# A change to a kernel

A Trainium2 kernel in raw Bass. Each change is traced through the code before it is run; then its result is given, and at the end why.

## The inputs

The reference program's inputs, by name, type and shape:

~~~text
x: float32 [64, 32, 512]
ctx_1024: float32 [64, 257, 512]
mask_Bx1x1xS2_fk0: float32 [64, 1, 1, 257]
L0_xattn_Wq: float32 [512, 512]
L0_xattn_bq: float32 [512]
L0_xattn_Wk: float32 [512, 512]
L0_xattn_bk: float32 [512]
L0_xattn_Wv: float32 [512, 512]
L0_xattn_bv: float32 [512]
L0_xattn_Wo: float32 [512, 512]
L0_xattn_bo: float32 [512]
L0_attn_in_proj_w: float32 [512, 2048]
L0_attn_conv_w: float32 [1024, 1, 4]
L0_attn_conv_b: float32 [1024]
L0_attn_x_proj_w: float32 [1024, 33]
L0_attn_dt_w: float32 [1024]
L0_attn_dt_b: float32 [1024]
L0_attn_A_log: float32 [1024, 16]
L0_attn_D: float32 [1024]
L0_attn_out_proj_w: float32 [1024, 512]
L0_ffn_w1: float32 [2048, 512]
L0_ffn_b1: float32 [2048]
L0_ffn_w2: float32 [512, 2048]
L0_ffn_b2: float32 [512]
~~~

## The kernel

This version passes the check below. Parts that the changes do not touch are left out, as marked.

~~~python
from contextlib import ExitStack
import concourse.bass as bass
import numpy as np
from concourse import mybir
P = 128
ALU = mybir.AluOpType
ACT = mybir.ActivationFunctionType
AX = mybir.AxisListType
F32 = mybir.dt.float32
BF16 = mybir.dt.bfloat16
RMAX = bass.bass_isa.ReduceOp.max
B, S, D = 64, 32, 512
KEYS = 257
H, DEPTH = 16, 32
DI, NS, TAPS = 1024, 16, 4
FF = 2048
DC, IC, FC = D // P, DI // P, FF // P
BT = P // S
NT = B // BT
# ... lines 20 to 28 left out
def wait(engine, semaphore, value):
    if isinstance(value, int) and value <= 0:
        return
    engine.wait_ge(semaphore, value)
def perceiver_kernel(nc, x, ctx_kv, mask, Wq, bq, Wk, bk, Wv, bv, Wo, bo, Win, conv_w, conv_b, Wx,
# ... lines 34 to 44 left out
    with ExitStack() as ctx:
        def sem(name):
            return ctx.enter_context(nc.semaphore(name))
        bank = [ctx.enter_context(nc.psum_tensor(f"bank{i}", [P, 512], F32)) for i in range(8)]
        def keep(name, shape, dt=F32):
            return ctx.enter_context(nc.sbuf_tensor(name, shape, dt))
        idf = keep("idf", [P, P])
# ... lines 52 to 57 left out
        def sb(name, shape, dt=F32):
            taken[0] += -(-4 * int(np.prod(shape[1:])) // 32) * 32
            return first.enter_context(nc.sbuf_tensor(name, shape, dt))
        wq_sb = sb("wq_sb", [P, DC, D])
        wk_sb = sb("wk_sb", [P, DC, D])
        wv_sb = sb("wv_sb", [P, DC, D])
# ... lines 64 to 69 left out
        convw = sb("convw", [P, IC, TAPS])
        chan = sb("chan", [P, 4, IC])
        A_sb = sb("A_sb", [P, IC, NS])
        consts = sb("consts", [P, 4])
        x1 = sb("x1", [P, D])
# ... lines 75 to 77 left out
        xs = sb("xs", [P, IC, P])
        zs = sb("zs", [P, IC, P])
        dt = sb("dt", [P, IC, P])
        u = sb("u", [P, IC, P])
        bcd = sb("bcd", [2 * NS + 1, P])
        before_rows = taken[0]
        BC = sb("BC", [P, 2 * NS + 1, P])
        x2 = sb("x2", [P, D])
# ... lines 86 to 92 stand in the diff
        lastT = sb("lastT", [P, DC, B])
        KT = sb("KT", [P, DC, KEYS + 1])
        V = sb("V", [P, 2, D])
        maskb = sb("maskb", [P, KEYS])
        maskn = sb("maskn", [P, KEYS])
        Pr = sb("Pr", [P, DC, KEYS])
        PT = sb("PT", [P, 2, DC, P])
        Q = sb("Q", [P, HC, P])
        oT = sb("oT", [P, DC, P])
        soft = sb("soft", [P, 3, DC])
# ... lines 103 to 116 stand in the diff
        staging.enter_context(nc.sbuf_tensor("under", [P, before_mamba // 4], F32))
        wstage = [staging.enter_context(nc.sbuf_tensor("wstage0", [P, WORDS], F32))]
        staging.enter_context(nc.sbuf_tensor("between", [P, (before_rows - before_mamba) // 4 - WORDS], F32))
        wstage.append(staging.enter_context(nc.sbuf_tensor("wstage1", [P, WORDS], F32)))
        staging.close()
        second = ExitStack()
        def sc(name, shape, dt=F32):
            return second.enter_context(nc.sbuf_tensor(name, shape, dt))
# ... lines 125 to 128 left out
        w2qT = sc("w2qT", [P, FC, D], BF16)
        second.close()
        third = ExitStack()
        def sd(name, shape, dt=F32):
            return third.enter_context(nc.sbuf_tensor(name, shape, dt))
# ... lines 134 to 155 left out
        last_rows = sem("last_rows")
# ... lines 157 to 163 left out
        bias_stored = sem("bias_stored")
# ... lines 165 to 189 left out
        xnT_psum = sem("xnT_psum")
# ... lines 191 to 196 left out
        xn2T_psum = sem("xn2T_psum")
# ... lines 198 to 209 left out
        bc_loaded = [sem("b_loaded"), sem("c_loaded")]
        dt_step = sem("dt_step")
        dt_act = sem("dt_act")
# ... lines 213 to 218 stand in the diff
        y_ready = sem("y_ready")
        out_psum = sem("out_psum")
# ... lines 221 to 224 left out
        xn3T_psum = sem("xn3T_psum")
# ... lines 226 to 231 left out
        wq_stored = [sem(f"wq_stored{i}") for i in range(4)]
# ... lines 233 to 252 left out
        fmax_step = sem("fmax_step")
        o_ready = sem("o_ready")
# ... lines 255 to 265 stand in the diff
                        (3, "w"): ((3, 0), (3, 1)), (3, "e"): ((4, 0), (4, 1))}
        def schedule(part, engine):
# ... lines 268 to 281 left out
            def interval(ta, tm, to, more):
                here, front, back = ta is not None, tm is not None, to is not None
                for b in range(BT):
# ... lines 285 to 347 left out
                    if b == 2 and front:
                        part.mamba_softplus(tm)
                        part.mamba_gate(tm, keys)
# ... lines 351 to 353 left out
                    if b == 0 and front:
                        part.mamba_taps(tm)
                    if b == 1 and front:
                        part.mamba_silu(tm)
                        if not here:
                            part.weights_transpose(1)
                    place("p")
                    if b == 2 and front:
                        part.rows_load(tm, 1)
                    if following:
                        part.kv_values(g + 1, 0)
                    place("c")
                    if b == 0 and front:
                        part.mamba_conv(tm)
                    if b == 2 and back:
                        part.mamba_gated(to)
                    if b == 2 and front:
                        part.mamba_dt(tm)
                    if here:
                        part.weigh_values(g, ta, b)
                    if b == 2 and here and not front:
                        part.bias_table()
                    place("w")
                    if b == 2 and front:
                        part.mamba_skip(tm)
                    if b == 2 and back:
                        part.mamba_out(to)
                    if following:
# ... lines 382 to 384 left out
                    if b == 2 and front:
                        part.gate_silu(tm)
# ... lines 387 to 392 stand in the diff
                    place("e")
                    if b == 3 and front:
                        part.mamba_keep(tm)
                    if b == 3 and back:
                        part.out_transpose(to, keys)
# ... lines 398 to 401 left out
            interval(2, 1, 0, True)
            with engine.Fori(3, NT - 1) as t:
# ... lines 404 to 410 stand in the diff
            def weights_prepare(self, b, name): pass
            def weights_load(self): pass
            def weights_transpose(self, i): pass
            def kv_transpose(self, g, rows): pass
            def kv_keys(self, g, b, ta, tm, to, more): pass
# ... lines 416 to 448 left out
            def mamba_dt(self, t): pass
            def mamba_skip(self, t): pass
            def decays(self, t, halves): pass
            def scans(self, t, steps): pass
            def mamba_gated(self, t): pass
# ... lines 454 to 458 left out
            def ffn_prefetch(self): pass
# ... lines 460 to 468 left out
        def weight_piece(w, i):
            if i < 2:
                return w[0][FF // 2 * i:FF // 2 * (i + 1), :].rearrange("(i p) d -> p i d", p=P)
            return w[1][D // 2 * (i - 2):D // 2 * (i - 1), :].rearrange("(j p) f -> p j f", p=P)
        def weight_rows(tile, i):
            return tile.rearrange("p (a b) -> p a b", b=D if i < 2 else FF)
        def grouped(w, c):
# ... lines 476 to 481 stand in the diff
        @block.sync
        def _(sp):
# ... lines 484 to 490 stand in the diff
                for i, v in enumerate((bq, bk)):
                    for m in range(DC):
# ... lines 493 to 495 left out
            class Loads(Part):
                def load_context(self, g):
                    wait(sp, ctxT_psum, 2 * g)
                    sp.dma_start(ctx_sb[:], ctx_kv[g, 0:KF, :].rearrange("(h p) d -> p h d", p=P)
# ... lines 500 to 502 left out
                def bias_table(self):
                    sp.wait_ge(bias_ready, 1)
                    sp.dma_start(bias_dram, bias_rows).then_inc(bias_stored, 16)
                    sp.wait_ge(bias_stored, 16)
# ... lines 507 to 518 left out
                def load_x(self, t):
                    wait(sp, xbo_ready, t)
                    wait(sp, ln_done[0], t)
                    sp.dma_start(x_sb[:], x_rows[tile_rows(t), :]).then_inc(x_loaded, 16)
                    if isinstance(t, int) and t == 0:
                        rest_of_setup()
                def mamba_bcd(self, t, keys):
                    for i in range(2):
                        wait(sp, bc_loaded[i], 16 * t)
# ... lines 528 to 530 left out
                    sp.wait_ge(bcd_stored, 16 * (t + 1))
                    apart(sp)
                    wait(sp, dt_step, 10 * t)
# ... lines 534 to 540 stand in the diff
                def out_sum(self, t):
                    sp.wait_ge(x2_ready, t + 1)
                    apart(sp)
                    sp.dma_start(x2_dram[tile_rows(t), :], x2[:]).then_inc(x2_stored, 16)
                def out_transpose(self, t, keys):
                    sp.wait_ge(xn3T_copied, t + 1)
                    apart(sp)
# ... lines 548 to 553 left out
                    if b == BT - 1 and name == "e":
                        store_weight_piece(3)
# ... lines 556 to 561 stand in the diff
                    sp.wait_ge(x1_ready, NT)
                    for i in range(4):
                        sp.wait_ge(wq_stored[i], 16)
# ... lines 565 to 573 left out
            def store_weight_piece(i):
                sp.wait_ge(w_quantised, 2 * (i + 1))
                sp.dma_start(weight_piece((w1q_dram, w2q_dram), i), weight_rows(hb_words, i)).then_inc(wq_stored[i], 16)
# ... lines 577 to 616 left out
        @block.tensor
        def _(pe):
# ... lines 619 to 630 stand in the diff
            pe.wait_ge(last_vT_ready, 1)
            class Products(Part):
                def kv_transpose(self, g, rows):
                    wait(pe, v_copied, 2 * g)
                    wait(pe, xnT_copied, 1 if isinstance(g, int) and g == 1 else rows)
                    pe.wait_ge(ctx_loaded, 16 * (g + 1))
                    for i in range(2):
                        for c in (2 * i, 2 * i + 1):
                            for h in range(2):
                                at = (c % 2) * KF + h * P
                                last = pe.transpose(bank[i][:, at:at + P], ctx_sb[:, h, c * P:(c + 1) * P], idf[:])
                        last.then_inc(ctxT_psum, 1)
                def kv_keys(self, g, b, ta, tm, to, more):
                    wait(pe, k_copied, DC * g)
                    for j in range(2):
                        if b == 0 and j == 0 and to is not None:
                            wait(pe, xn3T_copied, to)
                        if b == 0 and j == 1:
                            wait(pe, x1_ready, ta)
                        if b == 1 and tm is not None:
                            pe.wait_ge(xpad_ready, 2 * tm + j + 1)
                        if b == 2 and j == 0 and tm is not None:
                            pe.wait_ge(bcd_copied, tm + 1)
                        if b == 3 and tm is not None:
                            pe.wait_ge(zs_ready, 2 * tm + j + 1)
# ... lines 656 to 671 left out
                def scores(self, g, t, b, to):
# ... lines 673 to 680 left out
                    if b == 3 and to is not None:
                        pe.wait_ge(x2_ready, to + 1)
                    apart(pe)
                    for j in range(HC):
                        for m in range(DC):
                            rows = slice(m * DEPTH, (m + 1) * DEPTH)
# ... lines 687 to 705 left out
                def bias_table(self):
                    pe.wait_ge(wo_loaded, 16)
                    for m in range(DC):
                        last = pe.matmul(bank[5][0:B, :], last_vT[:, m, :], wo_sb[:, m, :], start=(m == 0),
# ... lines 710 to 716 left out
                    last.then_inc(wo_psum, 1)
                def q_transpose(self, t):
# ... lines 719 to 725 stand in the diff
                        pe.wait_ge(k_copied, DC)
                        pe.wait_ge(wq_scaled, DC + 1)
                    if not (isinstance(t, int) and t < 2):
# ... lines 729 to 735 left out
                def mamba_transpose(self, t, keys):
                    if isinstance(t, int) and t == 0:
                        pe.wait_ge(w_loaded, 16 * OTHER_DMAS)
                    pe.wait_ge(ln_done[1], t + 1)
                    wait(pe, k_copied, keys - DC // 2)
# ... lines 741 to 747 stand in the diff
                        for c in range(DC):
                            n = (4 * q + e) * P
# ... lines 750 to 773 left out
                def mamba_out(self, t):
# ... lines 775 to 777 left out
                    for c in range(IC):
                        last = pe.matmul(bank[5][:], zs[:, c, :], wout_sb[:, c, :], start=(c == 0), stop=(c == IC - 1))
# ... lines 780 to 792 left out
                def out_transpose(self, t, keys):
                    pe.wait_ge(ln_done[2], t + 1)
# ... lines 795 to 801 stand in the diff
            with pe.Fori(0, NT * P // TB) as i:
                pe.wait_ge(xq_step, 2 * i + 2)
# ... lines 804 to 818 left out
        def _(act):
# ... lines 820 to 823 left out
            class Functions(Part):
# ... lines 825 to 839 left out
                def keys_copy(self, g, j):
                    wait(act, qk_psum, DC * g)
                    act.wait_ge(k_psum, 2 * g + j + 1)
                    for m in (2 * j, 2 * j + 1):
                        act.activation(KT[:, m, 0:KF], bank[6 + j][:, (m % 2) * KF:(m % 2 + 1) * KF],
                                       ACT.Identity, bias=bqkv[:, 1, m:m + 1]).then_inc(k_copied, 1)
# ... lines 846 to 849 left out
                def ln_q(self, t):
                    if isinstance(t, int) and t == 0:
                        act.wait_ge(early_loaded, 16 * EARLY_DMAS)
                        act.activation(A_sb[:], A_sb[:], ACT.Exp).then_inc(setup_act, 1)
                def q_transpose(self, t):
                    act.wait_ge(xnT_psum, t + 1)
                    wait(act, q_psum, t)
                    act.copy(xnT[:].rearrange("p c q -> p (c q)"), bank[0][:]).then_inc(xnT_copied, 1)
                def softmax(self, g):
                    for m in range(DC):
# ... lines 860 to 878 stand in the diff
                    for j in range(HC):
                        last = act.activation(Q[:, j, :], bank[7][:, j * P:(j + 1) * P], ACT.Identity,
# ... lines 881 to 886 left out
                def weigh_values(self, g, t, b):
# ... lines 888 to 890 left out
                    for j in range(HC):
                        rows = slice(j * DEPTH, (j + 1) * DEPTH)
                        act.copy(oT[rows, :, b * S:(b + 1) * S],
# ... lines 894 to 900 left out
                def mamba_transpose(self, t, keys):
                    if isinstance(t, int) and t == 0:
                        act.wait_ge(w_loaded, 16 * OTHER_DMAS)
                    act.wait_ge(xn2T_psum, t + 1)
# ... lines 905 to 912 left out
                def mamba_taps(self, t):
                    if isinstance(t, int) and t == 0:
                        act.wait_ge(w_quantised, 8)
                    wait(act, u_ready, 2 * t)
                    wait(act, bcd_psum, t)
                    act.wait_ge(xpad_ready, 2 * t + 2)
                    for c in range(IC):
                        act.activation(xs[:, c, :].rearrange("p (b s) -> p b s", s=S),
                                       xpad[:, c * BT:(c + 1) * BT, TAPS - 1:], ACT.Identity,
                                       scale=convw[:, c, TAPS - 1:TAPS], bias=chan[:, 0, c:c + 1]
                                       ).then_inc(tap_done, 1)
                def mamba_silu(self, t):
                    act.wait_ge(conv_done, (TAPS - 1) * IC * (t + 1))
                    act.activation(xs[:], xs[:], ACT.Silu).then_inc(xs_ready, 1)
                    act.preload_act_table_set("natural_log_exp_and_others")
                def mamba_bcd(self, t, keys):
                    act.wait_ge(bcd_psum, t + 1)
                    wait(act, bcd_stored, 16 * t)
                    act.copy(bcd[:], bank[6][0:2 * NS + 1, 0:P]).then_inc(bcd_copied, 1)
# ... lines 932 to 938 left out
                def mamba_softplus(self, t):
# ... lines 940 to 942 left out
                    act.activation(soft_tmp, soft_tmp, ACT.Exp, scale=-1.0).then_inc(dt_act, 1)
                    act.wait_ge(dt_act, 4 * t + 2)
                    for half in (slice(0, IC // 2), slice(IC // 2, IC)):
                        act.activation(soft_tmp[:, half, :], soft_tmp[:, half, :], ACT.Ln, bias=1.0).then_inc(dt_act, 1)
                def mamba_skip(self, t):
                    wait(act, y_ready, t)
                    act.wait_ge(xs_ready, t + 1)
                    for c in range(IC):
                        last = act.mul(xD[:, c, :], xs[:, c, :], chan[:, 3, c:c + 1])
                    last.then_inc(xsD_ready, 1)
                def decays(self, t, halves):
                    first = isinstance(t, int) and t == 0
                    for c, half in halves:
# ... lines 956 to 964 stand in the diff
                                dt[:, c, :].rearrange("p (b s) -> p b s", s=S)[:, :, 1:],
                                ACT.Exp, scale=A_sb[:, c, n:n + 1])
                        if half == 1:
                            last.then_inc(dA_ready, 1)
                def out_transpose(self, t, keys):
                    act.wait_ge(xn3T_psum, t + 1)
                    if not (isinstance(t, int) and t == 0):
# ... lines 972 to 979 left out
            with act.Fori(0, NT * P // TB) as i:
                for f in range(FC):
                    act.wait_ge(h_psum, FC * i + f + 1)
                    act.activation(h_sb[:, f, bass.ds(i * TB, TB)], bank[f % 8][:], ACT.Relu,
                                   scale=fs[:, 5, f:f + 1], bias=fs[:, 7, f:f + 1]).then_inc(h_ready, 1)
            act.wait_ge(f_scaled, 2)
            act.wait_ge(h_ready, 8 + FC * (NT * P // TB))
            with act.Fori(0, NT // 2) as i:
                for r in range(2):
                    blk = h_sb[:, :, tile_rows(2 * i + r)]
                    act.activation(blk, blk, ACT.Identity, scale=fg[:, 6:7], bias=fg[:, 7:8]).then_inc(hr_step, 1)
        @block.gpsimd
        def _(pool):
# ... lines 993 to 995 left out
            def rstd(i, t):
# ... lines 997 to 999 left out
                pool.tensor_scalar(stats[:, i, 8:9], stats[:, i, 7:8], LN_EPS, None, ALU.add).then_inc(ln_rstd[i], 1)
                pool.wait_ge(ln_rstd[i], 3 * t + 1)
                pool.tensor_tensor(stats[:, i, 9:10], stats[:, i, 8:9], consts[:, 0:1], ALU.pow).then_inc(ln_rstd[i], 1)
# ... lines 1003 to 1006 left out
            class Side(Part):
                def kv_keys(self, g, b, ta, tm, to, more):
                    wait(pool, scored, DC * g)
                    pool.wait_ge(mask_loaded, 16 * (g + 1))
                    apart(pool)
                    pool.tensor_scalar(maskn[:], maskb[:], -NEG, 1.0, ALU.mult, ALU.mult).then_inc(mask_scaled, 1)
                def ln_q(self, t):
                    rstd(0, t)
                def residual(self, t):
                    pool.wait_ge(x_loaded, 16 * (t + 1))
                    wait(pool, x1_ready, t)
                    if isinstance(t, int) and t == 0:
                        pool.tensor_copy(xbo[:], x_sb[:]).then_inc(xbo_ready, 1)
                    else:
                        pool.wait_ge(bias_loaded, 16 * BT * (t + 1))
                        apart(pool)
# ... lines 1023 to 1028 stand in the diff
                    pool.memset(xpad[:, :, 0:TAPS - 1], 0.0).then_inc(xpad_zeroed, 1)
                def out_norm(self, t):
                    rstd(2, t)
                    pool.wait_ge(ln_rstd[2], 3 * t + 3)
                    wait(pool, max_step, 2 * t)
                    apart(pool)
# ... lines 1035 to 1040 stand in the diff
                    apart(pool)
                    pool.tensor_copy(x2[:], x1[:]).then_inc(x1_kept, 1)
            schedule(Side(), pool)
# ... lines 1044 to 1048 left out
            with pool.Fori(0, NT // 4) as i:
                for q in range(4):
                    pool.wait_ge(x2_loaded[q], 16 * (i + 1))
                    pool.tensor_tensor(x2r[:, q, :], x2r[:, q, :], brow, ALU.add).then_inc(xb_ready, 1)
        @block.vector
# ... lines 1054 to 1060 stand in the diff
            dve.wait_ge(kv_loaded, 16 * KV_DMAS)
            dve.tensor_copy(KT[:, :, KF:KEYS], bqkv[:, 1, :].unsqueeze(2)).then_inc(kcol_ready, 1)
            dve.wait_ge(last_psum, 1)
            dve.tensor_tensor(last_vT, bank[2][:, 0:DC * B].rearrange("p (m b) -> p m b", b=B),
                              bqkv[:, 2, :].unsqueeze(2).broadcast_to([P, DC, B]), ALU.add).then_inc(last_vT_ready, 1)
            def layernorm_statistics(i, t, rows):
                dve.bn_stats(stats[:, i, 0:6], rows).then_inc(ln_stat[i], 1)
                wait(dve, ln_rstd[i], 3 * t)
                dve.wait_ge(ln_stat[i], 2 * t + 1)
                apart(dve)
                dve.bn_aggr(stats[:, i, 6:8], stats[:, i, 0:6]).then_inc(ln_stat[i], 1)
            steps = [0]
            def step(instruction):
                steps[0] += 1
                instruction.then_inc(fstep, 1)
                dve.wait_ge(fstep, steps[0])
            class Elementwise(Part):
# ... lines 1078 to 1094 left out
                def weights_scale(self, i):
# ... lines 1096 to 1100 left out
                    rows = weight_rows(wstage[i % 2][:], i)
                    for k in range(n):
                        at = n * (i % 2) + k
                        dve.tensor_scalar(rows[:, k, :], rows[:, k, :], fs[:, row + 1, at:at + 1], ROUND,
                                          ALU.mult, ALU.add).then_inc(w_scaled, 1)
                def weights_round(self, i, half):
                    if half == 0:
                        dve.wait_ge(w_scaled, (FC // 2, FC, FC + DC // 2, FC + DC)[i])
                        if i > 0:
                            dve.wait_ge(wq_stored[i - 1], 16)
# ... lines 1111 to 1118 left out
                def ln_q_rows(self, t):
                    if isinstance(t, int) and t == 0:
# ... lines 1121 to 1124 left out
                        dve.tensor_scalar(bqkv[:, 0, :], bqkv[:, 0, :], -QSCALE, None, ALU.mult).then_inc(wq_scaled, 1)
                        dve.wait_ge(wq_scaled, DC + 1)
                        dve.wait_ge(setup_act, 1)
                        dve.tensor_scalar(A_sb[:], A_sb[:], -1.0, None, ALU.mult).then_inc(setup_own, 1)
                        dve.wait_ge(setup_own, 2)
                def score_pass(self, g, m):
                    dve.wait_ge(qk_psum, DC * g + m + 1)
                    apart(dve)
                    dve.tensor_tensor_reduce(Pr[:, m, :], bank[2 + m][:, 0:KEYS], maskn[:], 1.0, HIGHEST,
                                             ALU.add, ALU.min, soft[:, 0, m:m + 1]).then_inc(scored, 1)
# ... lines 1135 to 1143 left out
                def x1_write(self, t):
# ... lines 1145 to 1148 left out
                    if isinstance(t, int) and t == 0:
                        dve.tensor_tensor(x1[:], bank[7][:], xbo[:], ALU.add).then_inc(x1_part, 1)
                        dve.wait_ge(x1_part, 1)
                        dve.wait_ge(bias_loaded, 16 * BT)
                        dve.tensor_tensor(x1[:], x1[:], bo_sb[:], ALU.add).then_inc(x1_ready, 1)
                    else:
                        dve.tensor_tensor(x1[:], bank[7][:], xbo[:], ALU.add).then_inc(x1_ready, 1)
                def bias_table(self):
                    dve.wait_ge(bias_psum, 1)
                    dve.wait_ge(early_loaded, 16 * EARLY_DMAS)
                    dve.tensor_tensor(bias_rows, bank[5][0:B, :], bo_sb[0:B, :], ALU.add).then_inc(bias_ready, 1)
                def mamba_norm(self, t):
                    dve.wait_ge(x1_ready, t + 1)
                    if isinstance(t, int) and t == 0:
                        dve.wait_ge(bias_stored, 16)
                        dve.wait_ge(w_loaded, 16 * OTHER_DMAS)
                    layernorm_statistics(1, t, x1[:])
                def mamba_conv(self, t):
                    dve.wait_ge(xpad_zeroed, t + 1)
                    for half in range(2):
                        for k in range(1, TAPS):
                            for c in range(4 * half, 4 * half + 4):
# ... lines 1171 to 1173 left out
                                if k == 1:
                                    dve.wait_ge(tap_done, IC * t + c + 1)
                                else:
                                    dve.wait_ge(conv_done, (TAPS - 1) * (IC * t + 4 * half) + 4 * (k - 2) + c % 4 + 1)
                                dve.scalar_tensor_tensor(acc, src, tap, acc, ALU.mult, ALU.add).then_inc(conv_done, 1)
                def mamba_steps(self, t):
                    dve.wait_ge(dtrow_loaded, 16 * (t + 1))
                    wait(dve, dA_ready, IC * t)
                    for c in range(IC):
                        dve.tensor_scalar(dt[:, c, :], BC[:, 2 * NS, :], chan[:, 1, c:c + 1], chan[:, 2, c:c + 1],
                                          ALU.mult, ALU.add).then_inc(dt_step, 1)
                def mamba_dt(self, t):
                    for i, half in enumerate((slice(0, IC // 2), slice(IC // 2, IC))):
                        dve.wait_ge(dt_act, 4 * t + 3 + i)
                        dve.scalar_tensor_tensor(dt[:, half, :], dt[:, half, :], 0.0, soft_tmp[:, half, :],
                                                 ALU.max, ALU.add).then_inc(dt_step, 1)
                    for i, half in enumerate((slice(0, IC // 2), slice(IC // 2, IC))):
                        dve.wait_ge(dt_step, 10 * t + 9 + i)
# ... lines 1192 to 1228 stand in the diff
                    dve.wait_ge(xsD_ready, t + 1)
                    dve.tensor_tensor(u[:], u[:], xD[:], ALU.add).then_inc(y_step, 1)
                    dve.wait_ge(y_step, t + 1)
                    dve.wait_ge(zs_ready, 2 * (t + 1))
                    dve.tensor_tensor(zs[:], u[:], zs[:], ALU.mult).then_inc(y_ready, 1)
                def out_sum(self, t):
# ... lines 1235 to 1237 left out
                    apart(dve)
                    dve.tensor_tensor_reduce(x2[:], bank[5][:], x2[:], 1.0, LOWEST, ALU.add, ALU.max,
                                             stats[:, 2, 11:12]).then_inc(x2_ready, 1)
                def out_norm(self, t):
                    dve.wait_ge(x2_ready, t + 1)
                    layernorm_statistics(2, t, x2[:])
# ... lines 1244 to 1256 left out
            dve.tensor_tensor(fs[:, 7, :], fs[:, 7, :], fs[:, 5, :], ALU.mult).then_inc(f_scaled, 1)
            def quantise_block(i):
                dve.wait_ge(xb_loaded, 16 * (i + 1))
                dve.tensor_scalar(xblk[:], xblk[:], fg[:, 2:3], ROUND, ALU.mult, ALU.add).then_inc(xq_step, 1)
# ... lines 1261 to 1285 left out
            def result_rows(j, q, stored):
# ... lines 1287 to 1289 left out
                dve.tensor_tensor(orow[:, r, :], bank[r][:], srow, ALU.mult).then_inc(row_step, 1)
                dve.wait_ge(row_step, j + 3)
                dve.wait_ge(xb_ready, j + 1)
                dve.tensor_tensor(orow[:, r, :], orow[:, r, :], x2r[:, q, :], ALU.add).then_inc(o_ready, 1)
# ... lines 1294 to 1296 left out
            dve.tensor_scalar(srow, srow, fg[:, 5:6], None, ALU.mult).then_inc(row_prep, 1)
# ... lines 1298 to 1300 left out
            dve.tensor_tensor(brow, brow, orow[:, 0, :], ALU.mult).then_inc(row_prep, 1)
            dve.wait_ge(row_prep, 3)
            dve.tensor_scalar(brow, brow, ROUND, ROUND, ALU.add, ALU.subtract).then_inc(row_prep, 1)
            dve.wait_ge(row_prep, 4)
            dve.tensor_tensor(brow, brow, srow, ALU.mult).then_inc(row_prep, 1)
# ... lines 1306 to 1320 left out
def kernel(**inputs):
# ... lines 1322 to 1330 left out
    for name, a in given:
        arrays[f"in_{name}_dram"] = a
        args.append(nc.dram_tensor(f"in_{name}_dram", a.shape, _mybir.dt.from_np(a.dtype), kind="ExternalInput").ap())
    args.append(nc.dram_tensor("out_0_dram", (B, S, D), _mybir.dt.float32, kind="ExternalOutput").ap())
# ... lines 1335 to 1337 left out
~~~

## The check

Each version is built for the chip and then run in the instruction-level simulator with its race detector on. The run must end, and the outputs must be finite and agree with the reference within bounds. A version can fail by a data race, a semaphore race, a deadlock, NaN or inf, wrong values, a read of memory that it has not written, or a refusal by the build. The simulator fills memory that was never written with NaN and refuses most reads of bytes that still belong to an earlier tile. The race detector takes semaphore waits and drains, with what follows from them, as order. Queue order serves between TensorE's matmuls and transposes, except in the row-tile case below; on another engine it does not order a compute instruction's write after an earlier compute instruction's read, whatever the distance. It also counts as data races, when nothing orders them, two engines on one PSUM bank and 32-partition quadrant, reads included; two matmuls from different row tiles of one tiling mode into one bank and quadrant; and two Pool instructions in which different Q7 cores both read or both write the same 16 partitions, the cores being counted from each operand's start partition. A wait on an engine's compute instruction covers its earlier compute instructions. Most reads of SBUF or PSUM bytes last written under another tensor's name are refused, padding included.

## Change 1, to the kernel above

~~~diff
--- before.py
+++ after.py
@@ -86,7 +86,7 @@
         xpad_flat = sb("xpad", [P, IC * BT * (S + TAPS - 1)])
         xD = sb("xD", [P, IC, P])
         stats = sb("stats", [P, 3, 12])
-        ln_out = sb("ln_out", [P, 3, D])
+        ln_out = sb("ln_out", [P, D])
         before_attention = taken[0]
         ctx_sb = sb("ctx_sb", [P, 2, D])
         ctxT = sb("ctxT", [P, DC, KF])
@@ -103,14 +103,13 @@
         x_sb = sb("x_sb", [P, D])
         xbo = sb("xbo", [P, D])
         xnT = sb("xnT", [P, DC, P])
-        sb("apart", [P, 800])
         dA = sb("dA", [P, 2, NS * BT, S])
-        hb = sb("hb", [P, NS, P])
+        hb = sb("hb", [P, 2, NS, P])
         xpad = xpad_flat[:].rearrange("p (e s) -> p e s", s=S + TAPS - 1)
         soft_tmp = xpad_flat[:, 0:IC * P].rearrange("p (c q) -> p c q", q=P)
-        last_vT = ln_out[:, 2, 0:DC * B].rearrange("p (m b) -> p m b", b=B)
-        bias_rows = ln_out[0:B, 1, :]
-        hb_words = hb[:].rearrange("p n q -> p (n q)").bitcast(BF16)
+        last_vT = x1[:, 0:DC * B].rearrange("p (m b) -> p m b", b=B)
+        bias_rows = x2[0:B, :]
+        hb_words = hb[:, 0].rearrange("p n q -> p (n q)").bitcast(BF16)
         first.close()
         staging = ExitStack()
         WORDS = 4 * IC * P
@@ -213,6 +212,7 @@
         u_ready = sem("u_ready")
         dA_ready = sem("dA_ready")
         scan_step = sem("scan_step")
+        hb_added = sem("hb_added")
         sum_step = sem("sum_step")
         xsD_ready = sem("xsD_ready")
         y_step = sem("y_step")
@@ -255,11 +255,16 @@
         x2_loaded = [sem(f"x2_loaded{q}") for q in range(4)]
         out_stored = [sem("out_stored0"), sem("out_stored1")]
         block = ctx.enter_context(nc.Block())
-        FINISH = {(0, "a"): range(14, 15), (0, "b"): range(15, 17), (0, "c"): range(17, 21), (0, "e"): range(21, 22),
-                  (1, "a"): range(22, 23), (1, "b"): range(23, 25), (1, "c"): range(25, 27), (1, "d"): range(27, 28),
-                  (2, "a"): range(28, 29), (2, "b"): range(29, 31), (2, "c"): range(31, 32)}
-        BEGIN = {(2, "w"): range(0, 1), (2, "d"): range(1, 2), (2, "e"): range(2, 4), (3, "a"): range(4, 5),
-                 (3, "b"): range(5, 7), (3, "c"): range(7, 9), (3, "d"): range(9, 11), (3, "e"): range(11, 14)}
+        CHAIN = [(0, 0), (0, 1), (0, 2)]
+        for c in range(1, IC):
+            CHAIN += [(c, 0), (c, 1), (c - 1, 3), (c, 2)]
+        CHAIN.append((IC - 1, 3))
+        DONE = {step: k + 1 for k, step in enumerate(CHAIN)}
+        FINISH = {(0, "a"): range(14, 15), (0, "b"): range(15, 16), (0, "c"): range(16, 20), (0, "e"): range(20, 22),
+                  (1, "a"): range(22, 23), (1, "b"): range(23, 24), (1, "c"): range(24, 26), (1, "d"): range(26, 27),
+                  (2, "a"): range(27, 28), (2, "b"): range(28, 31), (2, "c"): range(31, 32)}
+        BEGIN = {(2, "w"): range(0, 1), (2, "d"): range(1, 2), (2, "e"): range(2, 3), (3, "a"): range(3, 4),
+                 (3, "b"): range(4, 6), (3, "c"): range(6, 8), (3, "d"): range(8, 10), (3, "e"): range(10, 14)}
         FINISH_DECAYS = {(0, "t"): ((5, 0), (5, 1)), (0, "w"): ((6, 0),), (1, "m"): ((6, 1),),
                          (1, "w"): ((7, 0),), (1, "d"): ((7, 1),)}
         BEGIN_DECAYS = {(2, "p"): ((0, 0), (0, 1)), (2, "w"): ((1, 0), (1, 1)), (3, "m"): ((2, 0),), (3, "p"): ((2, 1),),
@@ -387,6 +392,8 @@
                     place("d")
                     if b == 1 and front:
                         part.mamba_bcd(tm, keys)
+                    if b == 2 and back and not front:
+                        part.ffn_prefetch()
                     if b == 2 and back:
                         part.out_sum(to)
                         part.out_norm(to)
@@ -404,7 +411,6 @@
                 interval(t, t - 1, t - 2, True)
             interval(NT - 1, NT - 2, NT - 3, False)
             interval(None, NT - 1, NT - 2, False)
-            part.ffn_prefetch()
             interval(None, None, NT - 1, False)
         class Part:
             def load_context(self, g): pass
@@ -476,6 +482,10 @@
             return w[:, c, :].rearrange("p (j m d) -> p m j d", m=DC, d=DEPTH)
         def ungrouped(first, c):
             return wstage[1][:, first + c * D:first + (c + 1) * D].rearrange("p (m j d) -> p m j d", m=DC, d=DEPTH)
+        def tiles(n):
+            return min(n, NT) if isinstance(n, int) else n
+        def whole(c):
+            return c == IC - 1
         def apart(engine):
             engine.sem_inc(passed, 1)
         KV_DMAS, EARLY_DMAS, OTHER_DMAS = 13, 3, 8
@@ -484,7 +494,7 @@
             with nc.allow_non_contiguous_dma(reason="small vectors, once"):
                 sp.dma_start(idf[:], ident_f).then_inc(kv_loaded, 16)
                 sp.dma_start(idb[:], ident_b).then_inc(kv_loaded, 16)
-                sp.dma_start(ln_out[0:B, 0, :], ctx_kv[:, KEYS - 1, :]).then_inc(last_rows, 16)
+                sp.dma_start(ln_out[0:B, :], ctx_kv[:, KEYS - 1, :]).then_inc(last_rows, 16)
                 sp.dma_start(wv_sb[:], Wv.rearrange("(c p) n -> p c n", p=P)).then_inc(kv_loaded, 16)
                 sp.dma_start(wstage[1][:, 0:DC * D].rearrange("p (c n) -> p c n", n=D),
                              Wk.rearrange("(c p) n -> p c n", p=P)).then_inc(kv_loaded, 16)
@@ -534,7 +544,7 @@
                     sp.dma_start(BC[:, 2 * NS, :], bcd_dram[2 * NS].partition_broadcast(P)).then_inc(dtrow_loaded, 16)
                 def rows_load(self, t, i):
                     if not (isinstance(t, int) and t == 0):
-                        sp.wait_ge(scan_step, 4 * IC * t - 3 + 2 * i)
+                        sp.wait_ge(scan_step, 4 * IC * (t - 1) + DONE[IC - 1, 2 * i])
                     apart(sp)
                     sp.dma_start(BC[:, NS * i:NS * (i + 1), :], bcd_dram[NS * i:NS * (i + 1)].partition_broadcast(P)
                                  ).then_inc(bc_loaded[i], 16)
@@ -556,6 +566,7 @@
                 def ffn_prefetch(self):
                     sp.wait_ge(wT_copied, 2 * FC)
                     sp.wait_ge(xn3_stored, 16 * (NT - 1))
+                    sp.wait_ge(scan_step, 4 * IC * (NT - 1) + DONE[IC - 1, 1])
                     sp.dma_start(xblk[:], xn3_dram[:, :, 0:TB]).then_inc(xb_loaded, 16)
                 def weights_load(self):
                     sp.wait_ge(wo_psum, NT)
@@ -619,12 +630,12 @@
             pe.wait_ge(kv_loaded, 16 * KV_DMAS)
             pe.wait_ge(last_rows, 16)
             for c in range(DC):
-                last = pe.transpose(bank[0][:, c * B:(c + 1) * B], ln_out[0:B, 0, c * P:(c + 1) * P], idf[0:B, 0:B])
+                last = pe.transpose(bank[0][:, c * B:(c + 1) * B], ln_out[0:B, c * P:(c + 1) * P], idf[0:B, 0:B])
             last.then_inc(lastT_psum, 1)
             pe.wait_ge(lastT_copied, 1)
             for m in range(DC):
                 for c in range(DC):
-                    last = pe.matmul(bank[2][:, m * B:(m + 1) * B], wv_sb[:, c, m * P:(m + 1) * P], hb[:, c, 0:B],
+                    last = pe.matmul(bank[2][:, m * B:(m + 1) * B], wv_sb[:, c, m * P:(m + 1) * P], hb[:, 0, c, 0:B],
                                      start=(c == 0), stop=(c == DC - 1))
             last.then_inc(last_psum, 1)
             pe.wait_ge(wk_grouped, DC)
@@ -719,7 +730,7 @@
                     pe.wait_ge(ln_done[0], t + 1)
                     pe.wait_ge(v_copied, 1 if isinstance(t, int) and t == 0 else 2 * BT * t - 1)
                     for c in range(DC):
-                        last = pe.transpose(bank[0][:, c * P:(c + 1) * P], ln_out[:, 0, c * P:(c + 1) * P], idf[:])
+                        last = pe.transpose(bank[0][:, c * P:(c + 1) * P], ln_out[:, c * P:(c + 1) * P], idf[:])
                     last.then_inc(xnT_psum, 1)
                 def q_product(self, t):
                     if isinstance(t, int) and t == 0:
@@ -741,7 +752,7 @@
                     if not (isinstance(t, int) and t < 2):
                         pe.wait_ge(xn3T_copied, t - 1)
                     for c in range(DC):
-                        last = pe.transpose(bank[6][:, c * P:(c + 1) * P], ln_out[:, 1, c * P:(c + 1) * P], idf[:])
+                        last = pe.transpose(bank[6][:, c * P:(c + 1) * P], ln_out[:, c * P:(c + 1) * P], idf[:])
                     last.then_inc(xn2T_psum, 1)
                 def in_product(self, q):
                     for e in range(4):
@@ -795,7 +806,7 @@
                     wait(pe, k_copied, keys)
                     pe.wait_ge(zs_ready, 2 * NT if isinstance(t, int) and t == NT - 1 else 2 * (t + 2))
                     for c in range(DC):
-                        last = pe.transpose(bank[6][:, c * P:(c + 1) * P], ln_out[:, 2, c * P:(c + 1) * P], idf[:])
+                        last = pe.transpose(bank[6][:, c * P:(c + 1) * P], ln_out[:, c * P:(c + 1) * P], idf[:])
                     last.then_inc(xn3T_psum, 1)
             schedule(Products(), pe)
             pe.wait_ge(xn3T_copied, NT)
@@ -860,19 +871,24 @@
                         act.wait_ge(scored, DC * g + m + 1)
                         act.activation(Pr[:, m, :], Pr[:, m, :], ACT.Exp, scale=-1.0, bias=soft[:, 0, m:m + 1],
                                        accum_out=soft[:, 1, m:m + 1]).then_inc(exp_done, 1)
-                def layernorm_rows(self, i, t, rows, used):
+                def layernorm_rows(self, i, t, rows):
                     act.wait_ge(ln_rstd[i], 3 * (t + 1))
-                    wait(act, used, t)
-                    act.activation(ln_out[:, i, :], rows, ACT.Identity, scale=stats[:, i, 9:10],
+                    act.activation(ln_out[:], rows, ACT.Identity, scale=stats[:, i, 9:10],
                                    bias=stats[:, i, 10:11]).then_inc(ln_done[i], 1)
                 def ln_q_rows(self, t):
-                    self.layernorm_rows(0, t, x_sb[:], xnT_psum)
+                    wait(act, xn2T_psum, t - 1)
+                    self.layernorm_rows(0, t, x_sb[:])
                 def mamba_rows(self, t):
                     if isinstance(t, int) and t == 0:
                         act.wait_ge(bias_stored, 16)
-                    self.layernorm_rows(1, t, x1[:], xn2T_psum)
+                    wait(act, xnT_psum, tiles(t + 2))
+                    wait(act, xn3T_psum, t - 1)
+                    self.layernorm_rows(1, t, x1[:])
                 def out_rows(self, t):
-                    self.layernorm_rows(2, t, x2[:], xn3T_psum)
+                    wait(act, xnT_psum, tiles(t + 4))
+                    wait(act, xn2T_psum, tiles(t + 2))
+                    wait(act, xn3T_psum, t)
+                    self.layernorm_rows(2, t, x2[:])
                 def q_spread(self, t):
                     act.wait_ge(q_psum, t + 1)
                     wait(act, qk_psum, DC * BT * t)
@@ -956,9 +972,9 @@
                         if half == 0:
                             act.wait_ge(dt_step, 10 * t + (9 if c < IC // 2 else 10))
                             if c >= 2:
-                                act.wait_ge(scan_step, 4 * IC * t + 4 * (c - 2) + 2)
+                                act.wait_ge(scan_step, 4 * IC * t + DONE[c - 2, 1])
                             elif not first:
-                                act.wait_ge(scan_step, 4 * IC * t - 6 + 4 * c)
+                                act.wait_ge(scan_step, 4 * IC * (t - 1) + DONE[IC - 2 + c, 1])
                         for n in range(NS // 2 * half, NS // 2 * (half + 1)):
                             last = act.activation(
                                 dA[:, c % 2, n * BT:(n + 1) * BT, 1:],
@@ -1023,6 +1039,14 @@
                         pool.tensor_tensor(xbo[:], x_sb[:], bo_sb[:], ALU.add).then_inc(xbo_ready, 1)
                 def mamba_norm(self, t):
                     rstd(1, t)
+                def scans(self, t, steps):
+                    for k in steps:
+                        c, op = CHAIN[k]
+                        if op == 2 and not whole(c):
+                            pool.wait_ge(scan_step, 4 * IC * t + k + 1)
+                            apart(pool)
+                            pool.dma_start(hb[:, c % 2, 0:NS // 2, :], hb[:, c % 2, NS // 2:NS, :], accum_op=ALU.add
+                                           ).then_inc(hb_added, 16)
                 def mamba_pad(self, t):
                     wait(pool, dt_step, 10 * t)
                     apart(pool)
@@ -1035,6 +1059,8 @@
                     pool.tensor_scalar(xmax[:, 1:2], stats[:, 2, 11:12], stats[:, 2, 9:10], stats[:, 2, 10:11],
                                        ALU.mult, ALU.add).then_inc(max_step, 1)
                 def mamba_keep(self, t):
+                    if isinstance(t, int) and t == 0:
+                        pool.wait_ge(bias_stored, 16)
                     wait(pool, x2_stored, 16 * t)
                     wait(pool, ln_done[2], t)
                     pool.wait_ge(x1_ready, t + 1)
@@ -1054,7 +1080,7 @@
         def _(dve):
             dve.memset(xmax[:, 0:1], LOWEST).then_inc(setup_own, 1)
             dve.wait_ge(lastT_psum, 1)
-            dve.tensor_copy(hb[:, 0:DC, 0:B], bank[0][:, 0:DC * B].rearrange("p (c b) -> p c b", b=B)
+            dve.tensor_copy(hb[:, 0, 0:DC, 0:B], bank[0][:, 0:DC * B].rearrange("p (c b) -> p c b", b=B)
                             ).then_inc(lastT_copied, 1)
             dve.tensor_scalar(lastT[:], bank[0][:, 0:DC * B].rearrange("p (c b) -> p c b", b=B), -1.0, None, ALU.mult
                               ).then_inc(lastT_negated, 1)
@@ -1192,37 +1218,45 @@
                         dve.wait_ge(xs_ready, t + 1)
                         dve.tensor_tensor(u[:, half, :], dt[:, half, :], xs[:, half, :], ALU.mult).then_inc(u_ready, 1)
                 def scans(self, t, steps):
-                    flat = hb[:].rearrange("p n q -> p (n q)")
                     for k in steps:
-                        c = k // 4
-                        if k == 0:
-                            dve.wait_ge(u_ready, 2 * (t + 1))
-                            dve.wait_ge(bc_loaded[0], 16 * (t + 1))
-                            if isinstance(t, int) and t == 0:
-                                dve.wait_ge(wq_stored[3], 16)
-                        else:
-                            dve.wait_ge(scan_step, 4 * IC * t + k)
-                        if k % 4 == 0:
-                            ins = dve.tensor_tensor(hb[:], u[:, c, :].unsqueeze(1).broadcast_to([P, NS, P]),
+                        c, op = CHAIN[k]
+                        tile = hb[:, c % 2]
+                        flat = tile.rearrange("p n q -> p (n q)")
+                        if op == 0:
+                            if c == 0:
+                                dve.wait_ge(u_ready, 2 * (t + 1))
+                                dve.wait_ge(bc_loaded[0], 16 * (t + 1))
+                                if isinstance(t, int) and t == 0:
+                                    dve.wait_ge(wq_stored[3], 16)
+                            if c >= 2:
+                                dve.wait_ge(scan_step, 4 * IC * t + DONE[c - 2, 3])
+                            elif not (isinstance(t, int) and t == 0):
+                                dve.wait_ge(scan_step, 4 * IC * (t - 1) + DONE[IC - 2 + c, 3])
+                            ins = dve.tensor_tensor(tile, u[:, c, :].unsqueeze(1).broadcast_to([P, NS, P]),
                                                     BC[:, 0:NS, :], ALU.mult)
-                        elif k % 4 == 1:
+                        elif op == 1:
+                            dve.wait_ge(scan_step, 4 * IC * t + DONE[c, 0])
                             dve.wait_ge(dA_ready, IC * t + c + 1)
                             ins = dve.tensor_tensor_scan(flat, dA[:, c % 2].rearrange("p n s -> p (n s)"), flat, 0.0,
                                                          ALU.mult, ALU.add)
-                        elif k % 4 == 2:
-                            if k == 2:
+                        elif op == 2:
+                            dve.wait_ge(scan_step, 4 * IC * t + DONE[c, 1])
+                            if c == 0:
                                 dve.wait_ge(bc_loaded[1], 16 * (t + 1))
-                            ins = dve.tensor_tensor(hb[:], hb[:], BC[:, NS:2 * NS, :], ALU.mult)
+                            ins = dve.tensor_tensor(tile, tile, BC[:, NS:2 * NS, :], ALU.mult)
                         else:
-                            n = NS // 2
-                            for level in range(3):
-                                if level:
-                                    dve.wait_ge(sum_step, 3 * (IC * t + c) + level)
-                                dve.tensor_tensor(hb[:, 0:n, :], hb[:, 0:n, :], hb[:, n:2 * n, :], ALU.add
+                            dve.wait_ge(scan_step, 4 * IC * t + DONE[c, 2])
+                            if not whole(c):
+                                dve.wait_ge(hb_added, 16 * ((IC - 1) * t + c + 1))
+                            n = NS // 2 if whole(c) else NS // 4
+                            done = (2 * IC + 1) * t + 2 * c
+                            while n > 1:
+                                dve.tensor_tensor(tile[:, 0:n, :], tile[:, 0:n, :], tile[:, n:2 * n, :], ALU.add
                                                   ).then_inc(sum_step, 1)
+                                done += 1
+                                dve.wait_ge(sum_step, done)
                                 n //= 2
-                            dve.wait_ge(sum_step, 3 * (IC * t + c + 1))
-                            ins = dve.tensor_tensor(u[:, c, :], hb[:, 0, :], hb[:, 1, :], ALU.add)
+                            ins = dve.tensor_tensor(u[:, c, :], tile[:, 0, :], tile[:, 1, :], ALU.add)
                         ins.then_inc(scan_step, 1)
                 def mamba_gated(self, t):
                     dve.wait_ge(scan_step, 4 * IC * (t + 1))
~~~

### Trace

1. The hunks in order.
 - `ln_out` shrinks from `[P, 3, D]` to `[P, D]`.
 - The `"apart"` pad goes, `hb` gets two slots, `last_vT` moves into `x1`, `bias_rows` into `x2[0:B]`, and `hb_words` into slot 0 of `hb`.
 - Semaphore `hb_added` is new.
 - `CHAIN`/`DONE` replace the plain `4c+op` order; `FINISH`/`BEGIN` ranges shift.
 - `ffn_prefetch` moves to b=2 of the last interval and gains a `scan_step` wait.
 - `tiles` and `whole` are added.
 - Setup DMA, PE transposes and the setup copy use the new indices.
 - `rows_load` and `decays` waits are restated through `DONE`.
 - The three layernorm row writes get cross waits on `xnT_psum`, `xn2T_psum` and `xn3T_psum`.
 - Pool gains `scans` with an accumulating DMA, and `mamba_keep` waits `bias_stored`.
 - DVE `scans` is rewritten.

2. The chain. It begins (0,0),(0,1),(0,2), then for c≥1 come (c,0) at index 4c-1, (c,1) at 4c, (c-1,3) at 4c+1, (c,2) at 4c+2, and last (7,3) at 31. The length is 3+28+1 = 32, so `4*IC` per tile still holds. `BEGIN` covers 0..13 and `FINISH` 14..31 without gap: 14, 15, 16-19, 20-21, 22, 23, 24-25, 26, 27, 28-30, 31. Only DVE increments `scan_step`, in this order.

3. Is a slot of `hb` overwritten too soon? (c,0) for c≥2 waits `DONE[c-2, 3]`; for c=2 that is 6, met at index 5 before index 7. For c=0 of the next tile, `DONE[6, 3]` = 30; for c=1, `DONE[7, 3]` = 32. Each is the last user of that parity. (c,1), (c,2) and (c,3) wait for their predecessor in the same tile, so every read after write on DVE has a semaphore, which the Trainium skill's Vector page demands. (1,0) beside (0,2) shares only a read of `BC`. Closed.

4. The Pool DMA: `pool.dma_start(hb[:, c % 2, 0:NS // 2, :], hb[:, c % 2, NS // 2:NS, :], accum_op=ALU.add)`. It runs on the Pool queue, where the skill's DMA page allows accumulation; fp32 on both sides, 8·128 elements contiguous, partition in dim 0, halves disjoint. It starts after `scan_step` reaches k+1 of (c,2). DVE (c,3) waits `hb_added` ≥ 16((IC-1)t+c+1): 16 for (t=0,c=0), 112 for c=6, 128 for (1,0). Seven DMAs per tile match.

5. Can two of these DMAs share `hb_added` in flight, the trap the skill's DMA page warns of? DMA c+1 needs (c+1,2), issued after (c,3), which waited for DMA c in full. At the tile boundary c=7 has none. No overlap; the semaphore is clean.

6. The tree sums. For c<7 the DMA folds 16 to 8, then n=4 and n=2, two increments, and a last add into `u`. For c=7 n=8,4,2 gives three. Per tile 14+3 = 17 = 2·IC+1, and `done` starts at 17t+2c, 14 for c=7. Values are right.

7. `dA` and `BC`. Decays of c wait `DONE[c-2, 1]`; (7,0) waits 21, index 20, in (0,"e"), before (1,"w"). Next tile c=0,1 wait `DONE[6, 1]`=25 and `DONE[7, 1]`=29. Needed decays precede their scans: (5,1) is index 20 in (0,"e") after (0,"t"); (6,1) is 24 in (1,"c") after (1,"m"); (7,1) is 28 in (2,"b") after (1,"d"). `rows_load` waits 28 for the B rows, last read at index 27, and 31 for the C rows, last read at index 30. Sound.

8. Does Pool block? It meets each (c,2) place before the place of (c,3): (2,2) is index 10 and (2,3) index 13, both in (3,"e"); the DMA waits only for `scan_step` 11, which DVE passes before index 13. `mamba_keep` comes after (3,"e") and needs `ln_done[2]` ≥ tm, so it leans on `out_rows` before Pool reaches index 14 in the next (0,"a"). That chain is the next question.

9. One `ln_out` for three norms. In interval T the waits imply mamba_rows(T-1), ln_q_rows(T+1), out_rows(T-2). mamba_rows waits `xnT_psum` T+1 and `xn3T_psum` T-2: earlier readers are done. ln_q_rows(T+1) waits `xn2T_psum` T. out_rows waits `xnT_psum` T+2 and `xn2T_psum` T. ln_q_rows(1) has no wait, but ACT's `q_transpose(0)` waited `xnT_psum` 1 earlier. Tails: out_rows(13) waits min(17,16)=16, out_rows(15) min(17,16)=16 on `xn2T_psum`; in the Fori T≤14 gives at most 16.

10. Could out_rows(T-2) wait for a later q_transpose? The placing lines are left out. PE's `v_copied` threshold 8(T+1)-1 is half 0 of the last group of interval T, so q_transpose(T+1) stands between (2,"p") and the next half-0 values at (3,"p"). `out_norm` comes at (2,"d"), directly followed by `place("e")`, so out_rows is at b=3 and `out_transpose` after (3,"e"). The order is consistent on PE; on ACT it stays partly unseen.

11. `last_vT` in `x1`: written and read under `x1`; PE finishes before `bias_psum`, and DVE `bias_table` waits that before x1_write(0). `bias_rows` in `x2`: stored before `bias_stored`, for which the new Pool wait stands before the first `x2` copy. `wstage1` is 16384 bytes from `BC`, which has 16896, so `x2` is clear. The first `ln_out` write follows DVE's `lastT_psum` wait through the statistics.

12. Layout: -4096 -3200 +8192 = +896 bytes, small. Removing the pad moves `dA` toward `xblk`; the prefetch now waits 480+29 for t=15, the last `dA` read, index 28 in (2,"b"), before (2,"d"). SP reaches it with no later dependency. `hb_words` is 4096 bf16, the same size.

13. Weighing: no fault follows from the printed lines. The riskiest access is the accumulating DMA into `hb`, closed by `dve.wait_ge(hb_added, ...)` before (c,3). What remains is the unseen placing of `out_rows` (a deadlock if it were wrong) and the unseen overlay. The forecast is a pass.

Verdict before the run: it passes the check (chance of passing: 77 in 100).

### Result

The version passed the check. It also gave the right result on a Trainium2 chip.

## Why change 1 passed

A near version failed with a data race:

~~~text
RaceCondition: Single-core race (core 0)
READ(u) without proper synchronization with prior op WRITE(u) which is DVE instruction #287, but this READ is only synchronized with DVE instructions through #286.
Prior Instruction I-7070 : DVE TensorTensor wait:S[sum_step]>=16 out=[dt.float32@u_set+896:[[1024, 128], [1, 128]]] in=[dt.float32@hb_set+2048:[[4096, 128], [1, 128]], dt.float32@hb_set+2176:[[4096, 128], [1, 128]]] op=AluOpType.add  update:S[scan_step]++1
[cut]
~~~

From that version to this one (the hunks that bear on the fault; 3 others are left out):

~~~diff
--- before.py
+++ after.py
@@ -263,6 +263,6 @@
         FINISH = {(0, "a"): range(14, 15), (0, "b"): range(15, 16), (0, "c"): range(16, 20), (0, "e"): range(20, 22),
                   (1, "a"): range(22, 23), (1, "b"): range(23, 24), (1, "c"): range(24, 26), (1, "d"): range(26, 27),
-                  (2, "a"): range(27, 28), (2, "b"): range(28, 31), (2, "w"): range(31, 32)}
-        BEGIN = {(2, "c"): range(0, 1), (2, "d"): range(1, 2), (2, "e"): range(2, 3), (3, "a"): range(3, 4),
+                  (2, "a"): range(27, 28), (2, "b"): range(28, 31), (2, "c"): range(31, 32)}
+        BEGIN = {(2, "w"): range(0, 1), (2, "d"): range(1, 2), (2, "e"): range(2, 3), (3, "a"): range(3, 4),
                  (3, "b"): range(4, 6), (3, "c"): range(6, 8), (3, "d"): range(8, 10), (3, "e"): range(10, 14)}
         FINISH_DECAYS = {(0, "t"): ((5, 0), (5, 1)), (0, "w"): ((6, 0),), (1, "m"): ((6, 1),),
@@ -368,9 +368,11 @@
                     if following:
                         part.kv_values(g + 1, 0)
-                    if b == 2 and front:
-                        part.mamba_dt(tm)
                     place("c")
                     if b == 0 and front:
                         part.mamba_conv(tm)
+                    if b == 2 and back:
+                        part.mamba_gated(to)
+                    if b == 2 and front:
+                        part.mamba_dt(tm)
                     if here:
                         part.weigh_values(g, ta, b)
@@ -378,6 +380,4 @@
                         part.bias_table()
                     place("w")
-                    if b == 2 and back:
-                        part.mamba_gated(to)
                     if b == 2 and front:
                         part.mamba_skip(tm)
~~~

The easiest break is the handover of `u` between tiles. `mamba_gated` waits `dve.wait_ge(scan_step, 4 * IC * (t + 1))`, a bare count, so the old tile's last step must be the increment that reaches it. `(2, "c"): range(31, 32)` places (7,3) there, and the printed schedule then calls `mamba_gated`, then `mamba_dt`, which rewrites `u`. `(2, "w"): range(0, 1)` begins the new tile only after that.

The near version had `(2, "c"): range(0, 1)` and `(2, "w"): range(31, 32)`. After the old tile's step (7,2), `scan_step` stands at 31. The new tile's (0,0) makes it 32, and (7,3) makes it 33. The wait for 32 therefore no longer covers (7,3).

The message fits. The write at `u_set+896` is `u[:, 7, :]`, and `sum_step>=16` fits tile 0 if that version counted two tree adds for each of the eight values of `c` (inferred: its counting is not printed, and the version that passed would wait for 17 there). The reader is likely the add in `mamba_gated`; the message does not name it. It was synchronised through #286, likely the last tree add behind the wait for 16, and not through #287. The near version also called `mamba_dt` before (7,3), so new `u` data would overwrite the old tile's sums.

The deciding rule comes from the code and the message: a wait on a count does not cover an instruction that increments only after the count is reached. The Trainium skill agrees that queue order does not secure a DVE read after write.

The trace in hindsight. The forecast was right. Steps 2 to 7 decided it, closing the chain's indices, `hb`, the accumulating DMA, the sums, `dA` and `BC`. They left `u` open: no step checked that (7,3) precedes `mamba_gated`, `mamba_dt` and the next tile's (0,0), the order that the near version broke.

Step 3 is false in "shares only a read of `BC`": (1,0) reads `BC[:, 0:NS, :]` and (0,2) reads `BC[:, NS:2 * NS, :]`, different rows. It does no harm to the conclusion.

Step 10 rested partly on left-out placing lines, step 11 on left-out PE lines before `bias_psum`, and step 13 left the overlay open. The pass settles these for the simulator, and the correct chip result is separate evidence.

To carry over. When a software-pipelined loop is re-cut so that one tile's last steps and the next tile's first steps share a cumulative semaphore, check that every wait for the old tile's final count is reached by its own last step, and that the shared buffer is read before the next tile rewrites it.
